# Restacking the split q and k halves through DRAM scratch, with a new store semaphore and fewer, larger loads

A Trainium2 kernel in raw Bass, reviewed for correctness before it was run.

## The reference

~~~python
import numpy as np
import jax
import jax.numpy as jnp
def _softmax(x, axis=-1):
    return jax.nn.softmax(x, axis=axis)
def _gelu(x):
    return jax.nn.gelu(x, approximate=True)
def _silu(x):
    return jax.nn.silu(x)
def _sigmoid(x):
    return jax.nn.sigmoid(x)
def _layernorm(x, axis=-1, eps=1e-05):
    m = jnp.mean(x, axis=axis, keepdims=True)
    v = jnp.var(x, axis=axis, keepdims=True)
    return (x - m) / jnp.sqrt(v + eps)
def _scatter_add(tgt, idx, src, axis=0):
    return tgt.at[idx].add(src)
def _segment_sum(src, seg, n):
    return jax.ops.segment_sum(src, seg, n)
kernel_name = 'mk_adj_preln_d1_adj_r2_9495a3'
def setup_inputs(seed: int=0):
    np.random.seed(seed)
    _w = jnp.asarray
    def _rec_inputs():
        import jax
        import jax.numpy as jnp
        _gk = jax.random.key(seed)
        x = 7.22e-05 + 1 * jax.random.normal(jax.random.fold_in(_gk, 1), (8, 1024, 512), jnp.float32)
        _w = (1.0 + jnp.arange(1024, dtype=jnp.float32)) ** (-0.5)
        _w = _w / _w.mean()
        _pij = jnp.clip(0.00195312 * _w[:, None] * _w[None, :], 0.0, 1.0)
        _a = jax.random.uniform(jax.random.fold_in(_gk, 2), (8, 1024, 1024)) < _pij
        _a = jnp.logical_or(_a, jnp.eye(1024, dtype=bool))
        adj = _a.astype(jnp.int32)
        return (x, adj)
    x, adj = _rec_inputs()
    def _L0_gnn_setup():
        import jax, jax.numpy as jnp
        import numpy as np
        import math
        D_MODEL = 512
        N_HEADS = 16
        D_HEAD = D_MODEL // N_HEADS
        B, S = (4, 1024)
        key = jax.random.key(seed)
        ks = jax.random.split(key, 10)
        x = jax.random.normal(ks[0], (B, S, D_MODEL), dtype=jnp.float32)
        mask = jax.random.randint(ks[1], (B, S, S), 0, 2, dtype=jnp.int32)
        eye = jnp.eye(S, dtype=jnp.int32)[None]
        mask = jnp.maximum(mask, eye)
        std = 1.0 / math.sqrt(D_MODEL)
        Wq = jax.random.normal(ks[2], (D_MODEL, D_MODEL), dtype=jnp.float32) * std
        Wk = jax.random.normal(ks[3], (D_MODEL, D_MODEL), dtype=jnp.float32) * std
        Wv = jax.random.normal(ks[4], (D_MODEL, D_MODEL), dtype=jnp.float32) * std
        Wo = jax.random.normal(ks[5], (D_MODEL, D_MODEL), dtype=jnp.float32) * std
        bq = jnp.zeros((D_MODEL,), dtype=jnp.float32)
        bk = jnp.zeros((D_MODEL,), dtype=jnp.float32)
        bv = jnp.zeros((D_MODEL,), dtype=jnp.float32)
        bo = jnp.zeros((D_MODEL,), dtype=jnp.float32)
        return {'x': x, 'mask': mask, 'Wq': Wq, 'bq': bq, 'Wk': Wk, 'bk': bk, 'Wv': Wv, 'bv': bv, 'Wo': Wo, 'bo': bo}
    _L0_gnn_all = _L0_gnn_setup()
    _L0_gnn_in = {k: v for k, v in _L0_gnn_all.items() if k in ('Wq', 'bq', 'Wk', 'bk', 'Wv', 'bv', 'Wo', 'bo')}
    del _L0_gnn_all
    return {'x': x, 'adj': adj, 'L0_gnn_Wq': _L0_gnn_in['Wq'], 'L0_gnn_bq': _L0_gnn_in['bq'], 'L0_gnn_Wk': _L0_gnn_in['Wk'], 'L0_gnn_bk': _L0_gnn_in['bk'], 'L0_gnn_Wv': _L0_gnn_in['Wv'], 'L0_gnn_bv': _L0_gnn_in['bv'], 'L0_gnn_Wo': _L0_gnn_in['Wo'], 'L0_gnn_bo': _L0_gnn_in['bo']}
def reference(x, adj, L0_gnn_Wq, L0_gnn_bq, L0_gnn_Wk, L0_gnn_bk, L0_gnn_Wv, L0_gnn_bv, L0_gnn_Wo, L0_gnn_bo):
    import jax
    import jax.numpy as jnp
    def _L0_gnn_ref(x, mask, Wq, bq, Wk, bk, Wv, bv, Wo, bo):
        import jax, jax.numpy as jnp
        import numpy as np
        import math
        D_MODEL = 512
        N_HEADS = 16
        D_HEAD = D_MODEL // N_HEADS
        B, S = (4, 1024)
        b, s, _ = x.shape
        scale = 1.0 / math.sqrt(D_HEAD)
        def heads(t):
            return t.reshape(b, s, N_HEADS, D_HEAD).transpose(0, 2, 1, 3)
        q = heads(x @ Wq + bq)
        k = heads(x @ Wk + bk)
        v = heads(x @ Wv + bv)
        scores = jnp.einsum('bhqd,bhkd->bhqk', q, k) * scale
        scores = jnp.where(mask[:, None] == 0, -jnp.inf, scores)
        attn = jax.nn.softmax(scores, axis=-1)
        out = jnp.einsum('bhqk,bhkd->bhqd', attn, v)
        out = out.transpose(0, 2, 1, 3).reshape(b, s, D_MODEL)
        return out @ Wo + bo
    h = jnp.maximum(_layernorm(x, axis=-1), 0.0)
    x = x + _L0_gnn_ref(h, adj, L0_gnn_Wq, L0_gnn_bq, L0_gnn_Wk, L0_gnn_bk, L0_gnn_Wv, L0_gnn_bv, L0_gnn_Wo, L0_gnn_bo)
    return x
_drawn_inputs = setup_inputs
def setup_inputs(seed=0):
    import zlib
    import numpy as np
    out = dict(_drawn_inputs(seed))
    spreads = {'L0_gnn_bq': (0.0, 0.692),
     'L0_gnn_bk': (0.0, 0.8),
     'L0_gnn_bv': (0.0, 0.1),
     'L0_gnn_bo': (0.0, 0.1)}
    factors = {}
    for name, (base, spread) in spreads.items():
        noise = np.random.default_rng([zlib.crc32(name.encode()), seed]).standard_normal(out[name].shape)
        drawn = base * np.exp(spread * noise) if base else spread * noise
        out[name] = jnp.asarray(drawn.astype(out[name].dtype))
    for name, factor in factors.items():
        out[name] = (out[name] * factor).astype(out[name].dtype)
    return out
~~~

## The kernel before

This version passed the check below.

Parts that the change does not touch are left out, as marked.

~~~python
import concourse.bass as bass
from concourse import mybir
from contextlib import ExitStack
B, S, D, H, P = 8, 1024, 512, 16, 128
DH = D // H
DC = D // P
QT = S // P
HG = P // DH
SCALE = float(DH) ** -0.5
EPS = 1e-5
MASKED = -1e30
F32 = mybir.dt.float32
I32 = mybir.dt.int32
ALU = mybir.AluOpType
ACT = mybir.ActivationFunctionType
AX = mybir.AxisListType
def general_attention(nc, flag, x, adj, Wq, bq, Wk, bk, Wv, bv, Wo, bo, ident, out, scratch):
    qT_s, kT_s, v_s, o_s = scratch
    ctx = ExitStack()
    with ctx:
        def sb(name, shape, dt=F32):
            return ctx.enter_context(nc.sbuf_tensor("g_" + name, shape, dt))
        def sem(name):
            return ctx.enter_context(nc.semaphore("g_" + name))
# ... lines 25 to 48 left out
        ps = ctx.enter_context(nc.psum_tensor("g_ps", [P, 8, 512], F32))
# ... lines 50 to 68 left out
        WEIGHTS = 16 * 9
        TOKT = B * QT
# ... lines 71 to 81 left out
        def _(sp):
            def program():
                for n, wt in enumerate((Wq, Wk, Wv, Wo)):
                    sp.dma_start(w[n][:], wt.rearrange("(c p) n -> p c n", p=P)).then_inc(loaded, 16)
                for n, bias_ in enumerate((bq, bk)):
                    sp.dma_start(bqk[n][:], bias_).then_inc(loaded, 16)
                sp.dma_start(bv_row[:], bv.partition_broadcast(P)).then_inc(loaded, 16)
                sp.dma_start(bo_row[:], bo.partition_broadcast(P)).then_inc(loaded, 16)
                sp.dma_start(idt[:], ident).then_inc(loaded, 16)
                with sp.Fori(0, B) as b:
                    for t in range(QT):
# ... lines 93 to 99 left out
                with sp.Fori(0, B) as b:
                    sp.dma_start(edges[:], adj[bass.ds(b, 1)].rearrange("a (t p) k -> p (a t) k", p=P)).then_inc(edges_loaded, 16)
                    with sp.Fori(0, H) as h:
                        u = b * H + h
                        sp.dma_start(qT[:], qT_s[bass.ds(b, 1), bass.ds(h * DH, DH)].rearrange("a p n -> p (a n)")).then_inc(head_loaded, 16)
                        sp.dma_start(kT[:], kT_s[bass.ds(b, 1), bass.ds(h * DH, DH)].rearrange("a p n -> p (a n)")).then_inc(head_loaded, 16)
                        sp.dma_start(v[:], v_s[bass.ds(b, 1), :, bass.ds(h * DH, DH)].rearrange("a (t p) n -> p (a t) n", p=P)).then_inc(head_loaded, 16)
                        sp.wait_ge(o_copied, QT * u + QT)
                        sp.dma_start(o_s[bass.ds(b, 1), :, bass.ds(h * DH, DH)].rearrange("a (t p) n -> p (a t) n", p=P), o_h[:]).then_inc(o_stored, 16)
                sp.wait_ge(o_stored, 16 * B * H)
                with sp.Fori(0, TOKT) as i:
# ... lines 111 to 117 left out
        def _(dve):
            def program():
# ... lines 120 to 136 left out
                with dve.Fori(0, B) as b:
                    dve.wait_ge(edges_loaded, 16 * b + 16)
                    nc.vector.tensor_scalar(bias[:], edges[:], 0.0, MASKED, ALU.is_equal, ALU.mult).then_inc(bias_ready, 1)
                    dve.wait_ge(bias_ready, b + 1)
# ... lines 141 to 167 left out
        @block.scalar
        def _(act):
            def program():
                act.wait_ge(eps_set, 1)
                with act.Fori(0, TOKT) as i:
                    act.wait_ge(mv_ready, i + 1)
                    nc.scalar.activation(lnv[:], mv[:, 1:2], ACT.Ln, bias=eps[:]).then_inc(ln_ready, 1)
                    act.wait_ge(ln_ready, i + 1)
                    nc.scalar.activation(rstd[:], lnv[:], ACT.Exp, scale=-0.5).then_inc(rstd_ready, 1)
                    act.wait_ge(xT_ready, i + 1)
                    nc.scalar.activation(hT[:], ps_t, ACT.Relu).then_inc(hT_ready, 1)
                with act.Fori(0, B * H) as u:
                    for t in range(QT):
                        n = u * QT + t
                        act.wait_ge(shift_ready, n + 1)
                        nc.scalar.activation(prob[:], masked[:], ACT.Exp, bias=shift[:], scale=SCALE, accum_out=rowsum[:]).then_inc(prob_ready, 1)
            gated(act, program)
        @block.tensor
        def _(pe):
            def program():
                pe.wait_ge(loaded, WEIGHTS)
                with pe.Fori(0, TOKT) as i:
                    pe.wait_ge(xn_ready, i + 1)
                    for c in range(DC):
                        last = nc.tensor.transpose(ps_t[:, c, :], xn[:, c * P:(c + 1) * P], idt[:])
                    last.then_inc(xT_ready, 1)
                    pe.wait_ge(hT_ready, i + 1)
                    for n in range(2):
                        for m in range(DC):
# ... lines 197 to 201 left out
                with pe.Fori(0, B * H) as u:
                    pe.wait_ge(head_loaded, 48 * u + 48)
                    for t in range(QT):
                        n = u * QT + t
                        for half in range(2):
                            last = nc.tensor.matmul(ps[:, 4 + half, :], qT[:, t * P:(t + 1) * P], kT[:, half * 512:(half + 1) * 512], start=True, stop=True)
                        last.then_inc(score_ready, 1)
                        pe.wait_ge(prob_ready, n + 1)
                        for k in range(QT):
                            last = nc.tensor.transpose(ps_pt[:, k, :], prob[:, k * P:(k + 1) * P], idt[:])
                        last.then_inc(probT_ready, 1)
                        pe.wait_ge(probT_copied, n + 1)
                        for k in range(QT):
                            last = nc.tensor.matmul(ps_o, probT[:, k, :], v[:, k, :], start=k == 0, stop=k == QT - 1)
                        last.then_inc(o_ready, 1)
                with pe.Fori(0, TOKT) as i:
                    pe.wait_ge(o_loaded, 32 * i + 32)
                    for c in range(DC):
                        last = nc.tensor.transpose(ps_t[:, c, :], o_in[:, c * P:(c + 1) * P], idt[:])
                    last.then_inc(oT_ready, 1)
                    pe.wait_ge(oT_copied, i + 1)
                    for c in range(DC):
                        last = nc.tensor.matmul(ps_y, oT[:, c, :], w[3][:, c, :], start=c == 0, stop=c == DC - 1)
                    last.then_inc(y_ready, 1)
            gated(pe, program)
F16 = mybir.dt.float16
BF16 = mybir.dt.bfloat16
HALF = 512
UNITS = D // P
STEPS = QT
TILES = STEPS * HG
UP = 64.0
RING = 2 * HG
W_MAX = 120.0 / UP
LIM_W, LIM_B, LIM_N, LIM_QK = 0, 4, 5, 5 + 2 * HG
LIMITS = LIM_QK + HG
RMAX = bass.bass_isa.ReduceOp.max
BOUND_SQ = 36.0 ** 2 * 0.96
PROJ = [("q", 0), ("q", 1), ("k", 0), ("k", 1)]
def chunk_slots(up, first, last):
    if up == 0:
        ys = [] if first else [("y", t) for t in range(QT)]
        at = list(enumerate(PROJ + [("v", 0)])) + [(5 + n, y) for n, y in enumerate(ys)] + [(13, ("v", 1)), (14, ("n", 0))]
    elif up < UNITS - 1:
        at = [(2 * n + 1, c) for n, c in enumerate(PROJ + [("v", 0), ("v", 1), ("n", 0)])]
    elif last:
        at = []
    else:
        at = [(n, ("t", n)) for n in range(QT)] + [(8 + n, c) for n, c in enumerate(PROJ + [("v", 0), ("v", 1), ("n", 0)])]
    return dict(at)
def chunk_list(up, first, last):
    return [c for _, c in sorted(chunk_slots(up, first, last).items())]
PRO_CHUNKS = [("t", n) for n in range(QT)] + PROJ + [("v", 0), ("v", 1), ("n", 0)]
ALL = "qkvtyn"
SPLIT = "qkt"
def count(kinds, chunks):
    return sum(c[0] in kinds for c in chunks)
def chunks_before(kinds, b, up, first):
    n = count(kinds, PRO_CHUNKS)
    here = sum(count(kinds, chunk_list(k, first, False)) for k in range(up))
    if first:
        return n + here
    zero = sum(count(kinds, chunk_list(k, True, False)) for k in range(UNITS))
    each = sum(count(kinds, chunk_list(k, False, False)) for k in range(UNITS))
    return (b * each + (n + zero - each)) + here
def fast_attention(nc, x, adjT, Wq, bq, Wk, bk, Wv, bv, Wo, bo, ident, headones, rowones, out, flag):
    ctx = ExitStack()
    with ctx:
        def sb(name, shape, dt=F32):
            return ctx.enter_context(nc.sbuf_tensor(name, shape, dt))
        def sem(name):
            return ctx.enter_context(nc.semaphore(name))
        w_hi = [sb(f"w{n}_hi", [P, DC, D], F16) for n in "qkvo"]
        w_lo = [sb(f"w{n}_lo", [P, DC, D], F16) for n in "qkvo"]
        WQ, WK, WV, WO = range(4)
        b_in = sb("b_in", [P, 3, DC])
        b_up = sb("b_up", [P, 3, DC])
        bo_row = sb("bo_row", [P, D])
        idt = sb("idt", [P, P])
        head1 = sb("head1", [P, HG], BF16)
        ones = sb("ones", [P, 2, DH])
        eps = sb("eps", [P, 1])
        gap = sb("gap", [P, 1])
# ... lines 285 to 293 left out
        y_out = sb("y_out", [P, 2, D])
        part = {c: sb(f"{c}_part", [P, 2, S], F16) for c in "qk"}
        squares = sb("squares", [P, 2, S], BF16)
        norms = sb("norms", [P, 2 * QT * HG])
        stack = {c: sb(f"{c}_stack", [P, 2, HG, S], F16) for c in "qk"}
        v_sb = sb("v_sb", [P, 2, QT, P])
        ring = sb("ring", [P, RING, S])
        acc = sb("acc", [P, HG, S])
        o_raw = sb("o_raw", [P, S])
        rden = sb("rden", [P, HALF])
        rden_all = sb("rden_all", [P, S])
        ps = ctx.enter_context(nc.psum_tensor("ps", [P, 8, HALF], F32))
        BANK_O, BANK_D, BANK_M = 4, 6, 7
        ps_o = ps[:, BANK_O:BANK_O + 2, :].rearrange("p a n -> p (a n)")
        misc = ps[:, BANK_M, :]
        def ps_s(j):
            return ps[:, 2 * (j % 2):2 * (j % 2) + 2, :].rearrange("p a n -> p (a n)")
        names = ("w_loaded_0 w_loaded_1 w_hi_ready w_lo_ready const_ready const_loaded x_loaded_0 x_loaded_1 edges_loaded stack_loaded stored_0 stored_1 "
                 "chunk_ready chunk_act chunk_free score_ready score_masked prob_ready pv_done sum_done den_done "
                 "o_copied ln_done rden_ready o_scaled o_hi_ready o_ready shuffled mask_ready x_stats x_stat_each x_mean ln_var rstd_ready "
                 "x_normed x_biased y_ready limits_ready limits_everywhere verdict_step")
        s = {n: sem(n) for n in names.split()}
        x_loaded = [s["x_loaded_0"], s["x_loaded_1"]]
        w_loaded = [s["w_loaded_0"], s["w_loaded_1"]]
        stored = [s["stored_0"], s["stored_1"]]
        x_t = x.rearrange("b (t p) d -> b t p d", p=P)
        out_t = out.rearrange("b (t p) d -> b t p d", p=P)
        adj_t = adjT.rearrange("b (t p) q -> b t p q", p=P)
        def at(b):
            return bass.ds(b, 1)
        def slot_of(kt, h):
            return kt % 2 * HG + h
        def staging(n):
            return ring[:, 4 * (n % 2):4 * (n % 2) + 2, :].rearrange("p a (c n) -> p (a c) n", n=D)
# ... lines 328 to 333 left out
            within = {"y": 0, "s": 0 if first else QT // 2, "n": QT // 2 if first else QT}[use]
            eng.wait_ge(x_loaded[t % 2], 16 * (before + within + t // 2 + 1))
        def chunk_no(b, up, first, last, kind, t):
            return chunks_before(ALL, b, up, first) + chunk_list(up, first, last).index((kind, t))
        def split_no(b, up, first, last, kind, t):
            here = chunk_list(up, first, last)
            return chunks_before(SPLIT, b, up, first) + count(SPLIT, here[:here.index((kind, t))])
        block = ctx.enter_context(nc.Block())
        @block.sync
        def _(sp):
            def load_x(b, t):
                sp.dma_start(x_in[:, t % 2, :], x_t[at(b), t].rearrange("a p d -> p (a d)")).then_inc(x_loaded[t % 2], 16)
            def restack(parity, kind):
                for h in range(HG):
                    for quarter, hl in enumerate({"q": (0, 1, 0, 1), "k": (0, 0, 1, 1)}[kind]):
                        sp.dma_start(stack[kind][quarter * DH:(quarter + 1) * DH, parity, h, :],
                                     part[kind][h * DH:(h + 1) * DH, hl, :]).then_inc(s["stack_loaded"], 16)
            def load_edges(b, t):
                sp.dma_start(edges[:], adj_t[at(b), t].rearrange("a p q -> p (a q)")).then_inc(s["edges_loaded"], 16)
            for n, wt in enumerate((Wq, Wk, Wv, Wo)):
                if n >= 2:
                    sp.wait_ge(s["w_lo_ready"], n - 1)
                sp.dma_start(staging(n), wt.rearrange("(c p) n -> p c n", p=P)).then_inc(w_loaded[n % 2], 16)
                if n == 1:
                    for m, bias in enumerate((bq, bk, bv)):
                        sp.dma_start(b_in[:, m, :], bias).then_inc(s["const_loaded"], 16)
                    sp.dma_start(bo_row[:], bo.partition_broadcast(P)).then_inc(s["const_loaded"], 16)
                    sp.dma_start(idt[:], ident).then_inc(s["const_loaded"], 16)
                    sp.dma_start(head1[:], headones).then_inc(s["const_loaded"], 16)
                    sp.dma_start(ones[:], rowones).then_inc(s["const_loaded"], 16)
            for t in range(QT):
                if t >= 2:
                    sp.wait_ge(s["x_stats"], t - 1)
                load_x(0, t)
            for t in range(QT):
                if t < 2:
                    sp.wait_ge(s["x_stats"], QT - 1 + t)
                else:
                    sp.wait_ge(s["chunk_ready"], t - 1)
                load_x(0, t)
                if t:
                    sp.wait_ge(s["mask_ready"], t)
                load_edges(0, t)
            for n, kind in enumerate("qk"):
                sp.wait_ge(s["chunk_free"], QT + 2 * n + 2)
                restack(0, kind)
            def graph(b, first, last):
                for up in range(UNITS):
                    U = unit_no(b, up)
                    slots = chunk_slots(up, first, last)
                    for m in range(2 * STEPS):
                        kind, t = slots.get(m, (" ", 0))
                        if up == 0 and not first:
                            if m < 2:
                                sp.wait_ge(s["chunk_ready"], chunks_before(ALL, b, 0, first) - len(PROJ) - 3 - 1 + m)
                                load_x(b - 1, m)
                            if kind == "y":
                                sp.wait_ge(s["y_ready"], (b - 1) * QT + t + 1)
                                sp.dma_start(out_t[at(b - 1), t].rearrange("a p d -> p (a d)"), y_out[:, t % 2, :]).then_inc(stored[t % 2], 16)
                                if t < QT - 2:
                                    load_x(b - 1, t + 2)
                        if kind in "qk" and t == 1:
                            sp.wait_ge(s["chunk_free"], chunk_no(b, up, first, last, kind, t) + 1)
                            restack((up + 1) % 2, kind)
                        if last:
                            continue
                        if up == 1 and m < 2:
                            if not first:
                                sp.wait_ge(s["y_ready"], b * QT - 1 + m)
                            else:
                                sp.wait_ge(s["chunk_ready"], QT - 1 + m)
                            load_x(b + 1, m)
                        if up == 2 and m < QT - 2:
                            sp.wait_ge(s["x_stats"], (b + 1) * QT + m + 1)
                            load_x(b + 1, m + 2)
                        if up == 2 and QT <= m < QT + 2:
# ... lines 410 to 436 left out
        def _(pe):
# ... lines 438 to 440 left out
            def emit_chunk(n, splits, kind, t, hg, b, up):
                if kind == "t":
                    pe.wait_ge(s["x_normed"], (b + 1) * QT + t + 1)
                if kind == "y":
                    pe.wait_ge(s["o_ready"], UNITS * b)
                if kind == "n":
                    pe.wait_ge(s["chunk_act"], splits + 1)
                if not (isinstance(n, int) and n == 0):
                    pe.wait_ge(s["chunk_free"], n)
                cols = slice(hg * P, (hg + 1) * P)
                if kind == "t":
# ... lines 452 to 460 left out
                elif kind == "v":
                    for tt in range(QT // 2):
                        tok = slice((t * QT // 2 + tt) * P, (t * QT // 2 + tt + 1) * P)
                        for k, (w, h) in enumerate(((w_hi, hT_hi), (w_lo, hT_hi), (w_hi, hT_lo))):
                            for c in range(DC):
                                i = nc.tensor.matmul(misc[:, tt * P:(tt + 1) * P], h[:, c, tok], w[WV][:, c, cols],
                                                     start=k + c == 0, stop=k == 2 and c == DC - 1)
                elif kind == "n":
                    for j in range(2):
                        for tt in range(QT):
                            i = nc.tensor.matmul(misc[:, (j * QT + tt) * HG:(j * QT + tt + 1) * HG],
                                                 squares[:, j, tt * P:(tt + 1) * P], head1[:], start=True, stop=True)
                elif kind == "y":
                    for k, (w, o) in enumerate(((w_hi, oT_hi), (w_lo, oT_hi), (w_hi, oT_lo))):
                        for c in range(DC):
                            i = nc.tensor.matmul(misc, o[:, c, t * P:(t + 1) * P], w[WO][:, c, :],
                                                 start=k + c == 0, stop=k == 2 and c == DC - 1)
                i.then_inc(s["chunk_ready"], 1)
            def scores(U, up, j):
                kt, h = divmod(j, HG)
                T = U * TILES + j
                if j == 0:
                    pe.wait_ge(s["stack_loaded"], 16 * 2 * HG * 4 * (U + 1))
                if not (isinstance(T, int) and T < 2):
                    pe.wait_ge(s["score_masked"], T - 1)
                for half in range(2):
                    i = nc.tensor.matmul(ps[:, 2 * (j % 2) + half, :], stack["k"][:, up % 2, h, kt * P:(kt + 1) * P],
                                         stack["q"][:, up % 2, h, half * HALF:(half + 1) * HALF], start=True, stop=True)
                i.then_inc(s["score_ready"], 1)
            def pv(U, up, kt, half, very_first):
                if half == 0:
                    pe.wait_ge(s["prob_ready"], U * TILES + HG * (kt + 1))
                if kt == 0 and half == 0 and not very_first:
                    pe.wait_ge(s["o_copied"], 2 * U)
                for h in range(HG):
                    i = nc.tensor.matmul(ps[h * DH:(h + 1) * DH, BANK_O + half, :], v_sb[:, up % 2, kt, h * DH:(h + 1) * DH],
                                         ring[:, slot_of(kt, h), half * HALF:(half + 1) * HALF], start=kt == 0, stop=kt == STEPS - 1,
                                         tile_position=(0, h * DH))
                i.then_inc(s["pv_done"], 1)
            def den(src, begin, end):
                for half in range(2):
                    for h in range(HG):
                        i = nc.tensor.matmul(ps[h * DH:(h + 1) * DH, BANK_D, :], ones[:, half, :], src(h, half),
                                             start=begin and half == 0, stop=end and half == 1, tile_position=(0, h * DH))
# ... lines 505 to 509 left out
            def tail(U, up, m):
                if m in (0, 2):
                    pv(U, up, STEPS - 1, m // 2, False)
                if m == 1:
                    pe.wait_ge(s["sum_done"], 16 * U + 16)
                    den(in_acc, False, False)
                if m == 3:
                    den(in_ring(STEPS - 1), False, True)
            def graph(b, first, last):
                for up in range(UNITS):
                    U = unit_no(b, up)
                    slots = chunk_slots(up, first, last)
                    for j in range(TILES):
# ... lines 523 to 531 left out
                        if kt == 4 and h == 3:
                            if not (first and up == 0):
                                pe.wait_ge(s["ln_done"], U)
                            pe.wait_ge(s["sum_done"], 16 * U + 8)
                            den(in_acc, True, False)
                        if kt == 7 and h == 3:
                            den(in_ring(STEPS - 2), False, False)
                        if j % 2 == 1 and j // 2 in slots:
                            kind, t = slots[j // 2]
                            chunk(b, up, first, last, kind, t, (up + 1) % UNITS)
            pe.wait_ge(s["const_loaded"], 16 * 7)
            for n, (kind, t) in enumerate(PRO_CHUNKS):
                if n == 0:
                    pe.wait_ge(s["w_lo_ready"], 4)
                emit_chunk(n, count(SPLIT, PRO_CHUNKS) - 1, kind, t, 0, -1, 0)
            scores(0, 0, 0)
# ... lines 548 to 551 left out
            U = B * UNITS - 1
# ... lines 553 to 558 left out
        def _(act):
            def exp(U, j):
                act.wait_ge(s["score_masked"], U * TILES + j + 1)
                r = ring[:, slot_of(*divmod(j, HG)), :]
                nc.scalar.activation(r, r, ACT.Exp, scale=SCALE / UP / UP).then_inc(s["prob_ready"], 1)
            def chunk(n, kind, t, up, hg, restacked, normed, spare):
                act.wait_ge(s["chunk_ready"], n + 1)
                half = slice(t * HALF, (t + 1) * HALF)
                if kind == "t":
                    nc.scalar.activation(hT_hi[:, :, t * P:(t + 1) * P], misc.rearrange("p (c n) -> p c n", n=P), ACT.Relu).then_inc(s["chunk_act"], 1)
                elif kind in "qk":
                    j = "qk".index(kind)
                    if normed is not None:
                        act.wait_ge(s["chunk_ready"], normed)
                    nc.scalar.activation(squares[:, j, half], misc, ACT.Square, bias=b_in[:, j, hg:hg + 1], scale=1 / UP)
                    if restacked is not None:
                        act.wait_ge(s["stack_loaded"], restacked)
                    nc.scalar.activation(part[kind][:, 0, half], misc, ACT.Identity, bias=b_up[:, j, hg:hg + 1]).then_inc(s["chunk_act"], 1)
                elif kind == "v":
                    if spare is not None:
                        act.wait_ge(s["pv_done"], spare)
                    nc.scalar.activation(v_sb[:, (up + 1) % 2, t * QT // 2:(t + 1) * QT // 2, :],
                                         misc.rearrange("p (c n) -> p c n", n=P), ACT.Copy).then_inc(s["chunk_free"], 1)
            def copy_o(U, half):
                if half == 0 and not (isinstance(U, int) and U == 0):
                    act.wait_ge(s["o_ready"], U)
                act.wait_ge(s["pv_done"], 16 * U + 15 + half)
                nc.scalar.activation(o_raw[:, half * HALF:(half + 1) * HALF], ps[:, BANK_O + half, :], ACT.Copy).then_inc(s["o_copied"], 1)
            def reciprocal(U):
                act.wait_ge(s["den_done"], 4 * U + 4)
                nc.scalar.activation(rden[:], ps[:, BANK_D, :], ACT.Ln).then_inc(s["ln_done"], 1)
                act.wait_ge(s["ln_done"], U + 1)
                nc.scalar.activation(rden[:], rden[:], ACT.Exp, scale=-1.0).then_inc(s["rden_ready"], 1)
            def o_high(U, c, y_read):
                act.wait_ge(s["o_scaled"], U + 1)
                if y_read is not None:
                    act.wait_ge(s["chunk_ready"], y_read)
                nc.scalar.activation(oT_hi[:, c, :], o_raw[:], ACT.Identity, bias=b_up[:, 2, c:c + 1]).then_inc(s["o_hi_ready"], 1)
            def rstds(g):
                act.wait_ge(s["x_mean"], g + 1)
                nc.scalar.activation(rstd[:], mv[:, :, 1], ACT.Ln, bias=eps[:]).then_inc(s["ln_var"], 1)
                act.wait_ge(s["ln_var"], g + 1)
                nc.scalar.activation(rstd[:], rstd[:], ACT.Exp, scale=-0.5).then_inc(s["rstd_ready"], 1)
            def graph(b, first, last):
                for up in range(UNITS):
                    U = unit_no(b, up)
                    slots = chunk_slots(up, first, last)
                    for j in range(TILES):
# ... lines 607 to 613 left out
                                y_read = None
                                if up == 1 and not first:
                                    y_read = chunk_no(b, 0, first, last, "y", QT - 1) + 1
                                o_high(U - 1, (up - 1) % UNITS, y_read)
                        if up == 2 and j == 24 and not last:
                            rstds(b + 1)
                        if j % 2 == 0 and j // 2 - 1 in slots:
                            kind, t = slots[j // 2 - 1]
                            if kind in "qkvt":
                                normed = restacked = spare = None
                                if kind in "qk":
                                    normed = chunk_no(b, up, first, last, "q", 0)
                                    restacked = 16 * 2 * HG * 4 * (U + 1)
                                if kind == "v" and not (first and up == 0):
                                    spare = 16 * U
                                chunk(chunk_no(b, up, first, last, kind, t), kind, t, up, (up + 1) % UNITS, restacked, normed, spare)
            nc.scalar.preload_act_table_set("natural_log_exp_and_others")
            for n in range(4):
                act.wait_ge(w_loaded[n % 2], 16 * (n // 2 + 1))
                nc.scalar.activation(w_hi[n][:], staging(n), ACT.Copy, scale=UP).then_inc(s["w_hi_ready"], 1)
            act.wait_ge(s["const_ready"], 4)
            rstds(0)
            for n, (kind, t) in enumerate(PRO_CHUNKS):
                if kind in "qkvt":
                    chunk(n, kind, t, -1, 0, None, None, None)
            graph(0, True, False)
            with act.Fori(1, B - 1) as b:
                graph(b, False, False)
            graph(B - 1, False, True)
            U = B * UNITS - 1
# ... lines 644 to 648 left out
        def _(dve):
# ... lines 650 to 661 left out
            def chunk(n, nsplit, kind, t, hg, g, xwait):
# ... lines 663 to 669 left out
                elif kind in "qk":
                    nc.vector.scalar_tensor_tensor(out=part[kind][:, 1, half], in0=misc, scalar=b_up[:, "qk".index(kind), hg:hg + 1],
                                                   in1=part[kind][:, 0, half], op0=ALU.add, op1=ALU.subtract).then_inc(s["chunk_free"], 1)
                elif kind == "n":
                    nc.vector.tensor_tensor(norms[:], misc[:, 0:2 * QT * HG], norms[:], ALU.max).then_inc(s["chunk_free"], 1)
                elif kind == "y":
                    dve.wait_ge(s["x_biased"], g * QT + t + 1)
# ... lines 677 to 703 left out
            def to_mask(g, kt):
                dve.wait_ge(s["edges_loaded"], 16 * (g * QT + kt + 1))
                nc.vector.tensor_scalar(mask[:, kt, :], edges[:], 0.0, MASKED, ALU.is_equal, ALU.mult).then_inc(s["mask_ready"], 1)
            def spread(U):
# ... lines 708 to 719 left out
            def graph(b, first, last):
                for up in range(UNITS):
                    U = unit_no(b, up)
                    slots = chunk_slots(up, first, last)
                    for j in range(TILES):
# ... lines 725 to 753 left out
                        if j % 2 == 1 and (j - 3) // 2 in slots and j >= 3:
                            kind, t = slots[(j - 3) // 2]
                            if kind != "v":
                                n = chunk_no(b, up, first, last, kind, t)
                                ns = split_no(b, up, first, last, kind, t)
                                chunk(n, ns, kind, t, (up + 1) % UNITS, b - 1 if kind == "y" else None, None)
            nc.vector.memset(eps[:], EPS).then_inc(s["const_ready"], 1)
            nc.vector.memset(norms[:], 0.0).then_inc(s["const_ready"], 1)
            for n in range(4):
                dve.wait_ge(s["w_hi_ready"], n + 1)
                nc.vector.scalar_tensor_tensor(out=w_lo[n][:], in0=staging(n), scalar=UP, in1=w_hi[n][:], op0=ALU.mult, op1=ALU.subtract)\
                    .then_inc(s["w_lo_ready"], 1)
            dve.wait_ge(s["const_loaded"], 16 * 7)
            nc.vector.tensor_scalar(b_up[:], b_in[:], UP, None, ALU.mult).then_inc(s["const_ready"], 1)
            nc.vector.memset(gap[:], 0.0).then_inc(s["const_ready"], 1)
            dve.wait_ge(s["const_ready"], 4)
            for t in range(QT):
                statistic(None, True, 0, t)
# ... lines 772 to 782 left out
            U = B * UNITS - 1
# ... lines 784 to 792 left out
            nc.vector.scalar_tensor_tensor(out=limits[:, LIM_QK:LIMITS], in0=limits[:, LIM_N:LIM_N + HG], scalar=SCALE * SCALE,
                                           in1=limits[:, LIM_N + HG:LIM_QK], op0=ALU.mult, op1=ALU.mult).then_inc(s["verdict_step"], 1)
            nc.vector.tensor_scalar(limits[:, LIM_W:LIM_W + 4], limits[:, LIM_W:LIM_W + 4], BOUND_SQ / (W_MAX * UP), None, ALU.mult)\
                .then_inc(s["verdict_step"], 1)
            dve.wait_ge(s["verdict_step"], 2)
            nc.vector.reduce_max(largest[:], limits[:], AX.X).then_inc(s["verdict_step"], 1)
            dve.wait_ge(s["verdict_step"], 3)
            nc.vector.tensor_scalar(flag[:], largest[0:1, :], BOUND_SQ, None, ALU.is_gt).then_inc(s["verdict_step"], 1)
        @block.gpsimd
        def _(pool):
            def sums(U, kt, h, very_first):
                group, k = divmod(kt, 3)
                pool.wait_ge(s["prob_ready"], U * TILES + HG * kt + h + 1)
                if k == 1 and h == 0:
                    if group == 1:
# ... lines 808 to 818 left out
            def graph(b, first, last):
                for up in range(UNITS):
                    U = unit_no(b, up)
                    for kt in range(STEPS):
                        if up == 0 and not first:
                            for t in {1: (0, 1), 2: (), 3: (2,), 4: (3, 4), 5: (5, 6), 6: (7,)}.get(kt, ()):
                                bias_x(b, first, b - 1, t)
                        if kt in (1, 2, 4, 5):
                            for h in range(HG):
                                sums(U, kt, h, first and up == 0)
            pool.wait_ge(s["const_loaded"], 16 * 7)
            graph(0, True, False)
            with pool.Fori(1, B - 1) as b:
                graph(b, False, False)
            graph(B - 1, False, True)
            for t in range(QT):
                bias_x(None, False, B - 1, t)
            pool.wait_ge(s["limits_ready"], 6)
            nc.gpsimd.partition_all_reduce(limits[:, 0:LIM_QK], limits[:, 0:LIM_QK], P, RMAX).then_inc(s["limits_everywhere"], 1)
def program(nc, x, adj, adjT, Wq, bq, Wk, bk, Wv, bv, bv_cols, Wo, bo, ident, headones, rowones, out):
    scratch = [nc.dram_tensor(n, shape, F32, kind="Internal").ap()
               for n, shape in (("qT_s", [B, D, S]), ("kT_s", [B, D, S]), ("v_s", [B, S, D]), ("o_s", [B, S, D]))]
    with nc.sbuf_tensor("flag", [1, 1], I32) as flag:
        fast_attention(nc, x, adjT, Wq, bq, Wk, bk, Wv, bv_cols, Wo, bo, ident, headones, rowones, out, flag)
        general_attention(nc, flag[0:1, 0:1], x, adj, Wq, bq, Wk, bk, Wv, bv, Wo, bo, ident, out, scratch)
def kernel(x, adj, L0_gnn_Wq, L0_gnn_bq, L0_gnn_Wk, L0_gnn_bk, L0_gnn_Wv, L0_gnn_bv, L0_gnn_Wo, L0_gnn_bo):
    import numpy as np
    import concourse.bacc as bacc
    from concourse.bass_utils import run_bass_kernel_spmd
    nc = bacc.Bacc("TRN2", target_bir_lowering=False, num_devices=1)
    heads = np.arange(P)[:, None] // DH == np.arange(HG)
    rows = np.broadcast_to(np.arange(DH) % 2 == np.arange(2)[:, None], (P, 2, DH))
    arrays = {
        "x": x, "adj": adj, "adjT": np.swapaxes(np.asarray(adj), 1, 2),
        "Wq": L0_gnn_Wq, "bq": np.asarray(L0_gnn_bq).reshape(DC, P).T, "Wk": L0_gnn_Wk, "bk": np.asarray(L0_gnn_bk).reshape(DC, P).T,
        "Wv": L0_gnn_Wv, "bv": L0_gnn_bv, "bv_cols": np.asarray(L0_gnn_bv).reshape(DC, P).T, "Wo": L0_gnn_Wo, "bo": L0_gnn_bo,
        "ident": np.eye(P, dtype=np.float32), "headones": heads.astype(mybir.dt.np(BF16)), "rowones": rows.astype(np.float32),
    }
    arrays = {n: np.ascontiguousarray(a) for n, a in arrays.items()}
    args = [nc.dram_tensor(n, a.shape, mybir.dt.from_np(a.dtype), kind="ExternalInput").ap() for n, a in arrays.items()]
    out = nc.dram_tensor("out", (B, S, D), F32, kind="ExternalOutput").ap()
# ... lines 860 to 863 left out
~~~

## The change

The change replaces the 32 small SBUF-to-SBUF copies that build each unit's `stack` tiles with a round trip through internal DRAM. `store_parts` writes a whole `part[kind]` to `parts[kind]` in one DMA. `load_stack` then reads it back in four DMAs per kind, each filling one 32-partition quarter for all four heads. A new semaphore, `parts_stored`, gates both the loads and the reuse of `part`, and the loads are issued one slot after the store so that SP waits less.

~~~diff
--- before.py
+++ after.py
@@ -230,8 +230,9 @@
 UNITS = D // P
 STEPS = QT
 TILES = STEPS * HG
 UP = 64.0
+STACKED = 16 * 2 * P // DH
 RING = 2 * HG
 W_MAX = 120.0 / UP
 LIM_W, LIM_B, LIM_N, LIM_QK = 0, 4, 5, 5 + 2 * HG
 LIMITS = LIM_QK + HG
@@ -263,9 +264,9 @@
         return n + here
     zero = sum(count(kinds, chunk_list(k, True, False)) for k in range(UNITS))
     each = sum(count(kinds, chunk_list(k, False, False)) for k in range(UNITS))
     return (b * each + (n + zero - each)) + here
-def fast_attention(nc, x, adjT, Wq, bq, Wk, bk, Wv, bv, Wo, bo, ident, headones, rowones, out, flag):
+def fast_attention(nc, x, adjT, Wq, bq, Wk, bk, Wv, bv, Wo, bo, ident, headones, rowones, out, parts, flag):
     ctx = ExitStack()
     with ctx:
         def sb(name, shape, dt=F32):
             return ctx.enter_context(nc.sbuf_tensor(name, shape, dt))
@@ -307,9 +308,9 @@
         ps_o = ps[:, BANK_O:BANK_O + 2, :].rearrange("p a n -> p (a n)")
         misc = ps[:, BANK_M, :]
         def ps_s(j):
             return ps[:, 2 * (j % 2):2 * (j % 2) + 2, :].rearrange("p a n -> p (a n)")
-        names = ("w_loaded_0 w_loaded_1 w_hi_ready w_lo_ready const_ready const_loaded x_loaded_0 x_loaded_1 edges_loaded stack_loaded stored_0 stored_1 "
+        names = ("w_loaded_0 w_loaded_1 parts_stored w_hi_ready w_lo_ready const_ready const_loaded x_loaded_0 x_loaded_1 edges_loaded stack_loaded stored_0 stored_1 "
                  "chunk_ready chunk_act chunk_free score_ready score_masked prob_ready pv_done sum_done den_done "
                  "o_copied ln_done rden_ready o_scaled o_hi_ready o_ready shuffled mask_ready x_stats x_stat_each x_mean ln_var rstd_ready "
                  "x_normed x_biased y_ready limits_ready limits_everywhere verdict_step")
         s = {n: sem(n) for n in names.split()}
@@ -342,13 +343,15 @@
         @block.sync
         def _(sp):
             def load_x(b, t):
                 sp.dma_start(x_in[:, t % 2, :], x_t[at(b), t].rearrange("a p d -> p (a d)")).then_inc(x_loaded[t % 2], 16)
-            def restack(parity, kind):
-                for h in range(HG):
-                    for quarter, hl in enumerate({"q": (0, 1, 0, 1), "k": (0, 0, 1, 1)}[kind]):
-                        sp.dma_start(stack[kind][quarter * DH:(quarter + 1) * DH, parity, h, :],
-                                     part[kind][h * DH:(h + 1) * DH, hl, :]).then_inc(s["stack_loaded"], 16)
+            def store_parts(kind):
+                sp.dma_start(parts[kind], part[kind][:]).then_inc(s["parts_stored"], 16)
+            def load_stack(U, parity, kind):
+                sp.wait_ge(s["parts_stored"], 16 * (2 * U + "qk".index(kind) + 1))
+                for quarter, hl in enumerate({"q": (0, 1, 0, 1), "k": (0, 0, 1, 1)}[kind]):
+                    sp.dma_start(stack[kind][quarter * DH:(quarter + 1) * DH, parity, :, :],
+                                 parts[kind][:, hl, :].rearrange("(h p) n -> p h n", h=HG)).then_inc(s["stack_loaded"], 16)
             def load_edges(b, t):
                 sp.dma_start(edges[:], adj_t[at(b), t].rearrange("a p q -> p (a q)")).then_inc(s["edges_loaded"], 16)
             for n, wt in enumerate((Wq, Wk, Wv, Wo)):
                 if n >= 2:
@@ -375,9 +378,11 @@
                     sp.wait_ge(s["mask_ready"], t)
                 load_edges(0, t)
             for n, kind in enumerate("qk"):
                 sp.wait_ge(s["chunk_free"], QT + 2 * n + 2)
-                restack(0, kind)
+                store_parts(kind)
+            for kind in "qk":
+                load_stack(0, 0, kind)
             def graph(b, first, last):
                 for up in range(UNITS):
                     U = unit_no(b, up)
                     slots = chunk_slots(up, first, last)
@@ -391,11 +396,13 @@
                                 sp.wait_ge(s["y_ready"], (b - 1) * QT + t + 1)
                                 sp.dma_start(out_t[at(b - 1), t].rearrange("a p d -> p (a d)"), y_out[:, t % 2, :]).then_inc(stored[t % 2], 16)
                                 if t < QT - 2:
                                     load_x(b - 1, t + 2)
+                        if slots.get(m - 1) in (("q", 1), ("k", 1)):
+                            load_stack(U + 1, (up + 1) % 2, slots[m - 1][0])
                         if kind in "qk" and t == 1:
                             sp.wait_ge(s["chunk_free"], chunk_no(b, up, first, last, kind, t) + 1)
-                            restack((up + 1) % 2, kind)
+                            store_parts(kind)
                         if last:
                             continue
                         if up == 1 and m < 2:
                             if not first:
@@ -479,9 +486,9 @@
             def scores(U, up, j):
                 kt, h = divmod(j, HG)
                 T = U * TILES + j
                 if j == 0:
-                    pe.wait_ge(s["stack_loaded"], 16 * 2 * HG * 4 * (U + 1))
+                    pe.wait_ge(s["stack_loaded"], STACKED * (U + 1))
                 if not (isinstance(T, int) and T < 2):
                     pe.wait_ge(s["score_masked"], T - 1)
                 for half in range(2):
                     i = nc.tensor.matmul(ps[:, 2 * (j % 2) + half, :], stack["k"][:, up % 2, h, kt * P:(kt + 1) * P],
@@ -571,9 +578,9 @@
                     if normed is not None:
                         act.wait_ge(s["chunk_ready"], normed)
                     nc.scalar.activation(squares[:, j, half], misc, ACT.Square, bias=b_in[:, j, hg:hg + 1], scale=1 / UP)
                     if restacked is not None:
-                        act.wait_ge(s["stack_loaded"], restacked)
+                        act.wait_ge(s["parts_stored"], restacked)
                     nc.scalar.activation(part[kind][:, 0, half], misc, ACT.Identity, bias=b_up[:, j, hg:hg + 1]).then_inc(s["chunk_act"], 1)
                 elif kind == "v":
                     if spare is not None:
                         act.wait_ge(s["pv_done"], spare)
@@ -622,9 +629,9 @@
                             if kind in "qkvt":
                                 normed = restacked = spare = None
                                 if kind in "qk":
                                     normed = chunk_no(b, up, first, last, "q", 0)
-                                    restacked = 16 * 2 * HG * 4 * (U + 1)
+                                    restacked = 32 * (U + 1)
                                 if kind == "v" and not (first and up == 0):
                                     spare = 16 * U
                                 chunk(chunk_no(b, up, first, last, kind, t), kind, t, up, (up + 1) % UNITS, restacked, normed, spare)
             nc.scalar.preload_act_table_set("natural_log_exp_and_others")
@@ -837,10 +844,11 @@
             nc.gpsimd.partition_all_reduce(limits[:, 0:LIM_QK], limits[:, 0:LIM_QK], P, RMAX).then_inc(s["limits_everywhere"], 1)
 def program(nc, x, adj, adjT, Wq, bq, Wk, bk, Wv, bv, bv_cols, Wo, bo, ident, headones, rowones, out):
     scratch = [nc.dram_tensor(n, shape, F32, kind="Internal").ap()
                for n, shape in (("qT_s", [B, D, S]), ("kT_s", [B, D, S]), ("v_s", [B, S, D]), ("o_s", [B, S, D]))]
+    parts = {c: nc.dram_tensor(c + "_parts", [P, 2, S], F16, kind="Internal").ap() for c in "qk"}
     with nc.sbuf_tensor("flag", [1, 1], I32) as flag:
-        fast_attention(nc, x, adjT, Wq, bq, Wk, bk, Wv, bv_cols, Wo, bo, ident, headones, rowones, out, flag)
+        fast_attention(nc, x, adjT, Wq, bq, Wk, bk, Wv, bv_cols, Wo, bo, ident, headones, rowones, out, parts, flag)
         general_attention(nc, flag[0:1, 0:1], x, adj, Wq, bq, Wk, bk, Wv, bv, Wo, bo, ident, out, scratch)
 def kernel(x, adj, L0_gnn_Wq, L0_gnn_bq, L0_gnn_Wk, L0_gnn_bk, L0_gnn_Wv, L0_gnn_bv, L0_gnn_Wo, L0_gnn_bo):
     import numpy as np
     import concourse.bacc as bacc
~~~

## The check

The check is the build for the chip, then a run in the instruction-level simulator with its race detector on. The run must end, and the outputs must be finite and agree with the reference within bounds. The ways it can end:

A. it passes
B. a data race: two accesses to the same memory (SBUF, PSUM or DRAM) that nothing orders, a PSUM bank conflict among them
C. a semaphore race: a wait that different increments can meet, or an increment or clear that is not ordered with a wait and can change what the wait sees
D. deadlock or hang: instructions wait on each other for ever, whether the build finds the cycle, the simulator stops, or the run times out
E. NaN or inf turns up in an output or on the way
F. wrong values: finite, but they differ from the reference by more than the check allows
G. a read of memory that was never written or still holds another tile's data, or an access out of bounds
H. the build refuses the kernel: no space, an operand or instruction that the hardware rules do not allow, or a check of the builder such as low-precision accumulation
I. the chip stops the program with an error

## The review, before the run

**Layout and shapes.** `parts[kind][:, hl, :].rearrange("(h p) n -> p h n", h=HG)` gives [32, 4, 1024]. The destination `stack[kind][quarter * DH:(quarter + 1) * DH, parity, :, :]` has the same shape. Row h*32+p goes to partition quarter*32+p of head h, as before. All sides are F16. All four quarters are written, so no read of `stack` is uninitialised.

**Count on `stack_loaded`.** There are 2 kinds × 4 quarters × 16 = 128 per unit. `STACKED = 16 * 2 * P // DH` is 128, and PE waits `STACKED * (U + 1)`, the full total. Safe.

**Reuse of `part` in SBUF.** Unit U's chunks overwrite `part` after ACT waits `parts_stored` at `32 * (U + 1)`. By then U+1 pairs of stores have been issued, 32 each, so this is a full total. DVE's half follows ACT's `chunk_act`. The prologue writes `part` for the first time and needs no wait. Safe.

**Reuse of `parts` in DRAM.** It has one buffer per kind. The next store waits `chunk_free` for a chunk that PE issues after that unit's `scores(…, 0)`, which waited for every load of the previous contents. The chain is load, `stack_loaded`, PE, `chunk_ready`, ACT, DVE, `chunk_free`, SP. Safe.

**Reuse of `stack` by parity.** The loads for U+1 overwrite unit U-1's parity. SP has already passed a `chunk_free` whose matmul follows all of U-1's scores in PE order. Safe.

**Slots.** In unit position 0, q1 is slot 1 and k1 is slot 3, so the loads come at m = 2 and 4. In the middle units they are slots 3 and 7, with loads at 4 and 8. In the last position they are 9 and 11, with loads at 10 and 12. All lie inside 16 steps. `slots.get(-1)` is None. The final unit has no slots.

**Waits on `parts_stored` inside the graph.** The q load waits `16 * (2 * (U + 1) + 1)` before SP issues the k store, so only one store is outstanding. The k load then waits for the pair. Each threshold has one possible source.

**Waits on `parts_stored` in the prologue.** This place deserves the least trust. The order there is different:

- store q, after `chunk_free >= QT + 2`
- store k, after `chunk_free >= QT + 4`
- load q, after `parts_stored >= 16`
- load k, after `parts_stored >= 32`

Nothing makes SP observe the q store's completion before it issues the k store. The second `chunk_free` comes from PE, ACT and DVE work on the k chunks. In the prologue ACT runs with `restacked` None, so none of that chain touches `parts_stored`.

Both stores therefore add 16 to one semaphore without an order between them, and the threshold 16 can be met by k's increments or by a mixture. The Trainium skill's page "DMA: Bandwidth & Descriptors" says completion is not FIFO per issuing engine, and that two in-flight DMAs sharing a semaphore can satisfy a wait meant for the first. The load of `parts["q"]` would then read unfinished data.

The old restack waited only for the sum of its DMAs, so it was immune. Elsewhere the kernel splits such semaphores by parity (`x_loaded_0`/`x_loaded_1`, `stored_0`/`stored_1`), but not here. The q store may well finish first in simulated time, since two chunks of matmuls lie between the stores. That timing is not an ordering.

**Deadlock.** The new SP waits depend only on DMAs already issued. The deferred loads cross at most one slot of other SP waits, some not shown. No visible wait needs the next unit's scores.

**Build.** The new DRAM names do not clash with the SBUF names. One more semaphore is well inside 256, and the largest value of `parts_stored` is 1024.

**Numerics.** The bytes are only moved, so values do not change if the order holds.

Chances: A 0.16, B 0.09, C 0.68, D 0.02, E 0.01, F 0.01, G 0.01, H 0.02, I 0.00.

Forecast: C

## The result

The version failed with a semaphore race.

~~~text
SemaphoreRace: SP (I-115) waits for semaphore $102 parts_stored >= 16, which can be met by SP (I-111) (incremented it to 16) and also by SP (I-113) (incremented it to 32): on hardware the wait may pass after either.
~~~

## The repair

A later version passed the same check. Against the failing version:

~~~diff
--- before.py
+++ after.py
@@ -303,19 +303,19 @@
         o_raw = sb("o_raw", [P, S])
         rden = sb("rden", [P, HALF])
         rden_all = sb("rden_all", [P, S])
         ps = ctx.enter_context(nc.psum_tensor("ps", [P, 8, HALF], F32))
         BANK_O, BANK_D, BANK_M = 4, 6, 7
         ps_o = ps[:, BANK_O:BANK_O + 2, :].rearrange("p a n -> p (a n)")
         misc = ps[:, BANK_M, :]
         def ps_s(j):
             return ps[:, 2 * (j % 2):2 * (j % 2) + 2, :].rearrange("p a n -> p (a n)")
-        names = ("w_loaded_0 w_loaded_1 parts_stored w_hi_ready w_lo_ready const_ready const_loaded x_loaded_0 x_loaded_1 edges_loaded stack_loaded stored_0 stored_1 "
+        names = ("w_loaded_0 w_loaded_1 q_stored k_stored w_hi_ready w_lo_ready const_ready const_loaded x_loaded_0 x_loaded_1 edges_loaded stack_loaded stored_0 stored_1 "
                  "chunk_ready chunk_act chunk_free score_ready score_masked prob_ready pv_done sum_done den_done "
                  "o_copied ln_done rden_ready o_scaled o_hi_ready o_ready shuffled mask_ready x_stats x_stat_each x_mean ln_var rstd_ready "
                  "x_normed x_biased y_ready limits_ready limits_everywhere verdict_step")
         s = {n: sem(n) for n in names.split()}
         x_loaded = [s["x_loaded_0"], s["x_loaded_1"]]
         w_loaded = [s["w_loaded_0"], s["w_loaded_1"]]
         stored = [s["stored_0"], s["stored_1"]]
         x_t = x.rearrange("b (t p) d -> b t p d", p=P)
         out_t = out.rearrange("b (t p) d -> b t p d", p=P)
@@ -339,21 +339,21 @@
         def split_no(b, up, first, last, kind, t):
             here = chunk_list(up, first, last)
             return chunks_before(SPLIT, b, up, first) + count(SPLIT, here[:here.index((kind, t))])
         block = ctx.enter_context(nc.Block())
         @block.sync
         def _(sp):
             def load_x(b, t):
                 sp.dma_start(x_in[:, t % 2, :], x_t[at(b), t].rearrange("a p d -> p (a d)")).then_inc(x_loaded[t % 2], 16)
             def store_parts(kind):
-                sp.dma_start(parts[kind], part[kind][:]).then_inc(s["parts_stored"], 16)
+                sp.dma_start(parts[kind], part[kind][:]).then_inc(s[kind + "_stored"], 16)
             def load_stack(U, parity, kind):
-                sp.wait_ge(s["parts_stored"], 16 * (2 * U + "qk".index(kind) + 1))
+                sp.wait_ge(s[kind + "_stored"], 16 * (U + 1))
                 for quarter, hl in enumerate({"q": (0, 1, 0, 1), "k": (0, 0, 1, 1)}[kind]):
                     sp.dma_start(stack[kind][quarter * DH:(quarter + 1) * DH, parity, :, :],
                                  parts[kind][:, hl, :].rearrange("(h p) n -> p h n", h=HG)).then_inc(s["stack_loaded"], 16)
             def load_edges(b, t):
                 sp.dma_start(edges[:], adj_t[at(b), t].rearrange("a p q -> p (a q)")).then_inc(s["edges_loaded"], 16)
             for n, wt in enumerate((Wq, Wk, Wv, Wo)):
                 if n >= 2:
                     sp.wait_ge(s["w_lo_ready"], n - 1)
                 sp.dma_start(staging(n), wt.rearrange("(c p) n -> p c n", p=P)).then_inc(w_loaded[n % 2], 16)
@@ -573,19 +573,19 @@
                 half = slice(t * HALF, (t + 1) * HALF)
                 if kind == "t":
                     nc.scalar.activation(hT_hi[:, :, t * P:(t + 1) * P], misc.rearrange("p (c n) -> p c n", n=P), ACT.Relu).then_inc(s["chunk_act"], 1)
                 elif kind in "qk":
                     j = "qk".index(kind)
                     if normed is not None:
                         act.wait_ge(s["chunk_ready"], normed)
                     nc.scalar.activation(squares[:, j, half], misc, ACT.Square, bias=b_in[:, j, hg:hg + 1], scale=1 / UP)
                     if restacked is not None:
-                        act.wait_ge(s["parts_stored"], restacked)
+                        act.wait_ge(s[kind + "_stored"], restacked)
                     nc.scalar.activation(part[kind][:, 0, half], misc, ACT.Identity, bias=b_up[:, j, hg:hg + 1]).then_inc(s["chunk_act"], 1)
                 elif kind == "v":
                     if spare is not None:
                         act.wait_ge(s["pv_done"], spare)
                     nc.scalar.activation(v_sb[:, (up + 1) % 2, t * QT // 2:(t + 1) * QT // 2, :],
                                          misc.rearrange("p (c n) -> p c n", n=P), ACT.Copy).then_inc(s["chunk_free"], 1)
             def copy_o(U, half):
                 if half == 0 and not (isinstance(U, int) and U == 0):
                     act.wait_ge(s["o_ready"], U)
@@ -624,19 +624,19 @@
                                 o_high(U - 1, (up - 1) % UNITS, y_read)
                         if up == 2 and j == 24 and not last:
                             rstds(b + 1)
                         if j % 2 == 0 and j // 2 - 1 in slots:
                             kind, t = slots[j // 2 - 1]
                             if kind in "qkvt":
                                 normed = restacked = spare = None
                                 if kind in "qk":
                                     normed = chunk_no(b, up, first, last, "q", 0)
-                                    restacked = 32 * (U + 1)
+                                    restacked = 16 * (U + 1)
                                 if kind == "v" and not (first and up == 0):
                                     spare = 16 * U
                                 chunk(chunk_no(b, up, first, last, kind, t), kind, t, up, (up + 1) % UNITS, restacked, normed, spare)
             nc.scalar.preload_act_table_set("natural_log_exp_and_others")
             for n in range(4):
                 act.wait_ge(w_loaded[n % 2], 16 * (n // 2 + 1))
                 nc.scalar.activation(w_hi[n][:], staging(n), ACT.Copy, scale=UP).then_inc(s["w_hi_ready"], 1)
             act.wait_ge(s["const_ready"], 4)
             rstds(0)
~~~

## Which parts matter

Each of these was run through the same check:

- only the part of the repair at lines 633 to 633 (from `restacked = 32 * (U + 1)`) of the failing version: failed with a semaphore race, as before
- the repair without its part at lines 633 to 633 (from `restacked = 32 * (U + 1)`) of the failing version: deadlocked ("DeadlockException: Deadlock detected! / simulate(): machine quiescent with 54 timeline(s) still parked — deadlock: /   core 0 I-10317: parked on SemWait { wait: SyncWait { sync_type: semaphore, id: 119, ant_name: Some("prob_ready"), wait_mode: sem_ge_imm, wait_value: Some(5), wait_reg: None }, receive_overhead_ns: 35 }")

## Why

The fault lies in the prologue, where two stores on one semaphore can be in flight together and the first wait asks for only one store's worth.

`store_parts` adds 16 to `parts_stored` for either kind. The changed prologue loop does `sp.wait_ge(s["chunk_free"], QT + 2 * n + 2)` and then `store_parts(kind)`, for q and then for k. Only after that comes `for kind in "qk": load_stack(0, 0, kind)`.

The q load waits for `16 * (2 * U + "qk".index(kind) + 1)`, which at U = 0 is 16 * (0 + 0 + 1) = 16. No other visible wait on `parts_stored` has this threshold. Later SP waits ask for 32 or more, and ACT's `32 * (U + 1)` starts at 32.

The tool names the wait SP (I-115) at 16, met by SP (I-111), which raised the count to 16, and by SP (I-113), which raised it to 32. The first two increments are the two prologue stores, so I-111 is the q store and I-113 the k store. Between the stores SP waits only on `chunk_free`. That count comes from the chunk work, which in the prologue never looks at `parts_stored`, since `restacked` is `None` there. Nothing therefore orders the q store's completion before the k store's increments.

Inside `graph` the pattern is different. The q load, with its wait, comes one slot after the q store and before the k store. In unit position 0, for example, q is stored at m = 1 and loaded at m = 2, and k is stored at m = 3.

The repair gives each kind its own semaphore. `store_parts` increments `s[kind + "_stored"]`, and `load_stack` waits on the same one for `16 * (U + 1)`. The k store can no longer touch the count that the q load reads. A second q store is issued only after `chunk_free` for a new q chunk. ACT's share of that chunk has waited `q_stored` at `16 * (U + 1)`, so the previous q store is complete. Each threshold then has one source, so this removes the race and does not merely silence the check.

ACT's two lines go with the split: the wait on `s[kind + "_stored"]`, and `restacked = 16 * (U + 1)`, because each semaphore now counts half as fast. The part runs bear this out:

- The `restacked` line alone leaves the shared semaphore, and the race remains as before.
- The repair without that line deadlocks.

In the deadlock, ACT's stream reaches the first q chunk of unit 0 and waits `q_stored` at 32, ahead of the activation that writes `part` and increments `chunk_act`. By then only the prologue's q store has been issued, so the count stops at 16. The next q store stands later in SP's stream, behind the `chunk_free` wait for the second q chunk. ACT handles that second chunk after the one it is stuck on. ACT thus waits for SP's store, and SP's store waits for ACT.

The reported parking on `prob_ready` at 5 fits a follower: Pool's `sums` at U = 0, kt = 1, h = 0 waits for 0 + 4 + 0 + 1 = 5, and ACT's `exp` makes those increments. DVE's wait inside `chunk` is among the lines left out, so the link from ACT's `chunk_act` to `chunk_free` is inferred.

The DRAM round trip, the rearranged loads and `STACKED` are not at fault in themselves, since the repaired version keeps them and passes. The runs do not show whether moving the q load ahead of the k store would also pass (not run). They also do not show whether stale data was ever read.

## On a chip

It could do harm: the Trainium skill's page "DMA: Bandwidth & Descriptors" says that DMAs run on up to 16 engines which finish independently, and that two in flight on one semaphore can let a wait pass before the first has fully landed, with stale partitions seen on trn2. Here the q load could then read parts of `parts["q"]` that had not yet been stored, and unit 0 would compute with wrong q values. The chunk work between the two stores gives the q store time to land first, but no time is measured here and no run on a chip is shown.

## The review in hindsight

The review was right, and it named the cause as well as the letter. The deciding step was to list the prologue's SP order separately from the graph's, instead of letting "only one store is outstanding" stand for both. It then asked what SP must observe before the k store: "Nothing makes SP observe the q store's completion before it issues the k store."

It closed a possible escape by noting that ACT runs there with `restacked` None, so the `chunk_free` chain carries no knowledge of `parts_stored`. It also set aside the likely finishing order with "That timing is not an ordering," which is how the checker judged it. The tool's two candidate increments, to 16 and to 32, are the two stores the review listed. The runs shown contradict none of its other findings.

## What to carry to other kernels

When several DMAs share one semaphore and a wait asks for less than the total that may have been issued, check that the later ones are issued after the earlier ones are known to have completed, whether the issuer waited itself or through another engine's wait. Check the prologue on its own, because its order of stores and loads may differ from the loop's. When a shared semaphore is split, rescale every threshold that counts on it: here one threshold left at the old scale turned the repair into a deadlock.
